# A change to a kernel

A Trainium2 kernel in raw Bass. Each change is traced through the code before it is run; then its result is given, and at the end why.

## The inputs

From the reference program:

~~~python
kernel_name = 'mk_perceiver_d1_seqx_r8_3b9205'
~~~

The reference program's inputs, by name, type and shape:

~~~text
x: float32 [32, 64, 512]
ctx_4096: float32 [32, 128, 512]
L0_xattn_Wq_d: float32 [512, 64]
L0_xattn_W_qk: float32 [64, 512]
L0_xattn_Wkv_d: float32 [512, 32]
L0_xattn_Wv_u: float32 [32, 512]
L0_attn_Wqkv: float32 [512, 384]
L0_attn_bqkv: float32 [384]
L0_attn_Wo: float32 [128, 512]
L0_attn_bo: float32 [512]
L0_ffn_weight: float32 [512, 512]
L0_ffn_hadamard: float32 [512, 512]
~~~

## The kernel

This version passes the check below. Parts that the changes do not touch are left out, as marked.

~~~python
from contextlib import ExitStack
import numpy as np
import concourse.bass as bass
from concourse import mybir
F32 = mybir.dt.float32
BF16 = mybir.dt.bfloat16
ALU = mybir.AluOpType
ACT = mybir.ActivationFunctionType
AX = mybir.AxisListType
P = 128
B, SQ, SKV, E = 32, 64, 128, 512
PAIRS = B // 2
EC = E // P
NH, LAT = 16, 32
LQ = E // 8
D2 = E // 4
# ... lines 17 to 22 stand in the diff
            return ctx.enter_context(nc.sbuf_tensor(name, shape, dt))
        def sem(name):
            return ctx.enter_context(nc.semaphore(name))
        wq_raw = sb("wq_raw", [P, EC, LQ])
        wq_c = sb("wq_c", [P, EC, LQ])
        wkv4 = sb("wkv4", [P, EC, 4, LAT])
        wqk2 = sb("wqk2", [P, E])
        wv_bd = sb("wv_bd", [P, EC, P])
        wqkv_s = sb("wqkv_s", [P, EC, 3 * D2])
        b_qkv = sb("b_qkv", [P, 3])
        wo_s = sb("wo_s", [P, E])
# ... lines 34 to 40 left out
        tern_t = sb("tern_t", [P, EC, E], BF16)
# ... lines 42 to 46 left out
        scale_row = sb("scale_row", [P, E])
        ident = sb("ident", [P, P])
        ident_b = sb("ident_b", [P, P], BF16)
        mean_w = sb("mean_w", [P, P])
        power = sb("power", [P, 1])
        score_scale = sb("score_scale", [P, 1])
        xt = sb("xt", [P, 2, EC, P])
        ct = sb("ct", [P, 2, EC, 2 * SKV])
        xr = sb("xr", [P, 2, E])
        stat1 = sb("stat1", [P, 6])
        mv1 = sb("mv1", [P, 2])
        var1 = sb("var1", [P, 1])
        rstd1 = sb("rstd1", [P, 1])
        rstd1_d = sb("rstd1_d", [P, 2])
        cq = sb("cq", [P, P])
        ckv_t = sb("ckv_t", [P, 2, SKV])
        q_t = sb("q_t", [P, 2, EC, SQ])
        ckv_n = sb("ckv_n", [P, 2, LAT + 1])
        mx = sb("mx", [P, 2, 8])
        prob = sb("prob", [P, 2, 8, SKV])
        prob_t = sb("prob_t", [P, 2, 8, P])
        rsum = sb("rsum", [P, 2, 8, 1])
        u_n = sb("u_n", [P, NH * LAT])
        u_t = sb("u_t", [P, EC, P])
        x2 = sb("x2", [P, E])
        stat2 = sb("stat2", [P, 6])
        mv2 = sb("mv2", [P, 2])
        aux2 = sb("aux2", [P, 2])
        rstd2 = sb("rstd2", [P, 1])
        x2n = sb("x2n", [P, E])
        x2b = sb("x2b", [P, E])
        x2t = sb("x2t", [P, EC, P])
        q2 = sb("q2", [P, P])
        k2 = sb("k2", [P, P])
        v2 = sb("v2", [P, P])
        mx2 = sb("mx2", [P, 1])
        s2s = sb("s2s", [P, SQ])
        p2 = sb("p2", [P, P])
        sum2 = sb("sum2", [P, 1])
        rsum2 = sb("rsum2", [P, 1])
        p2t = sb("p2t", [P, P])
        o2t = sb("o2t", [P, P])
        x3 = sb("x3", [P, 2, E])
        stat3 = sb("stat3", [P, 6])
        mv3 = sb("mv3", [P, 2])
        aux3 = sb("aux3", [P, 2])
        rstd3 = sb("rstd3", [P, 1])
        x3n = sb("x3n", [P, E])
        x3t = sb("x3t", [P, EC, P])
        amax = sb("amax", [P, 1])
        qscale = sb("qscale", [P, 1])
        qinv = sb("qinv", [P, 1])
        z = sb("z", [P, E])
        qi = sb("qi", [P, E], BF16)
        qi_t = sb("qi_t", [P, EC, P], BF16)
        prod = sb("prod", [P, E])
        res = sb("res", [P, 2, E])
        ps = ctx.enter_context(nc.psum_tensor("ps", [P, 8, 512], F32))
        W0, W1, W2, W3 = 4, 5, 6, 7
        bank0b = ps[:, W0, :].bitcast(BF16)
        qit_bank = ps[:, W3, :].bitcast(BF16)[:, 0:E]
        ld_w = {k: sem("ld_" + k) for k in ("wq", "wkv", "wqk", "wv", "wqkv", "b", "wo", "w", "had")}
        ld_xt = [sem(f"ld_xt{i}") for i in range(2)]
        ld_ct = [sem(f"ld_ct{i}") for i in range(2)]
        ld_xr = [sem(f"ld_xr{i}") for i in range(2)]
        res_free = [sem(f"res_free{i}") for i in range(2)]
# ... lines 113 to 119 left out
        made = {k: sem("made_" + k) for k in names}
        read = {k: sem("read_" + k) for k in names}
        pt_made, pt_read = sem("pt_made"), [sem("pt_read_act"), sem("pt_read_dve")]
        done = {k: sem("done_" + k) for k in (
            "stat1", "mv1", "var1", "rstd1", "rstd1d", "mx", "exp", "rsum", "stat2", "mv2", "aux2", "rstd2", "x2n",
            "x2b", "mx2", "s2s", "exp2", "rsum2", "stat3", "mv3", "aux3", "rstd3", "x3n", "amax", "qscale", "qinv", "z",
            "qi", "res")}
        def after(eng, s, pair, per=1):
            if isinstance(pair, int) and pair < 0:
                return
            eng.wait_ge(s, (pair + 1) * per)
# ... lines 131 to 141 left out
        def pt_copy(eng, copy, a, g):
            eng.wait_ge(pt_made, a * 4 + g + 1)
            after(eng, made["u"], a - 1)
            return copy(prob_t[:, g // 2, 4 * (g % 2):4 * (g % 2) + 4, :],
                        ps[:, g, :].rearrange("p (i t) -> p i t", i=4))
        block = ctx.enter_context(nc.Block())
        @block.sync
        def _(sp):
# ... lines 150 to 161 left out
            for r in range(4):
                sp.dma_start(wkv4[:, :, r, :], wkv_d.rearrange("(c p) n -> p c n", p=P)).then_inc(ld_w["wkv"], 16)
            for r in range(2):
                sp.dma_start(wqk2[64 * r:64 * r + 64, :], w_qk).then_inc(ld_w["wqk"], 16)
            load(1, 1)
            sp.wait_ge(zero_wv, 1)
            for r in range(4):
                sp.dma_start(wv_bd[32 * r:32 * r + 32, :, 32 * r:32 * r + 32],
                             wv_u.rearrange("l (c r d) -> l c r d", c=EC, r=4)[:, :, r, :]).then_inc(ld_w["wv"], 16)
            sp.dma_start(w_rows[:], weight.rearrange("(c p) n -> p c n", p=P)).then_inc(ld_w["w"], 16)
            for s in range(3):
                sp.dma_start(b_qkv[:, s:s + 1], bqkv.rearrange("(s p o) -> s p o", p=P, o=1)[s]).then_inc(ld_w["b"], 16)
            sp.dma_start(bo_row[:], bo.rearrange("(o n) -> o n", o=1).to_broadcast([P, E])).then_inc(ld_w["b"], 16)
            sp.dma_start(wo_s[:], wo).then_inc(ld_w["wo"], 16)
            sp.dma_start(wqkv_s[:], wqkv.rearrange("(c p) n -> p c n", p=P)).then_inc(ld_w["wqkv"], 16)
            sp.dma_start(had_s[:], hadamard.rearrange("(c p) n -> p c n", p=P)).then_inc(ld_w["had"], 16)
            load(2, 0)
            load(3, 1)
            with sp.Fori(2, PAIRS // 2) as j:
# ... lines 181 to 184 left out
            for p in range(PAIRS - 4, PAIRS):
                store(p, p % 2)
            for par in range(2):
                sp.wait_ge(res_free[par], 16 * (1 + PAIRS // 2))
        @block.gpsimd
        def _(pool):
            nc.gpsimd.memset(mean_w[:], 1.0 / E).then_inc(consts_set, 1)
            nc.gpsimd.memset(power[:], -0.5).then_inc(consts_set, 1)
            nc.gpsimd.memset(score_scale[:], float(LAT) ** -0.5).then_inc(consts_set, 1)
            nc.gpsimd.memset(ckv_n[:], 1.0).then_inc(consts_set, 1)
            nc.gpsimd.memset(wv_bd[:], 0.0).then_inc(zero_wv, 1)
            nc.gpsimd.memset(ident[:], 0.0).then_inc(ident_set, 1)
            nc.gpsimd.memset(ident_b[:], 0.0).then_inc(ident_set, 1)
            nc.gpsimd.memset(p2[:], 0.0).then_inc(consts_set, 1)
            pool.wait_ge(ident_set, 2)
            for m in (ident, ident_b):
                nc.gpsimd.affine_select(out=m[:], in_=m[:], compare_op=ALU.not_equal, fill=1.0, base=0,
                                        pattern=[[-1, P]], channel_multiplier=1).then_inc(ident_set, 1)
# ... lines 203 to 315 stand in the diff
            V = nc.vector
            dve.wait_ge(mean_made, 1)
            V.tensor_tensor(wq_c[:], wq_raw[:], ps[:, W0, 0:LQ].unsqueeze(1).to_broadcast([P, EC, LQ]),
                            ALU.subtract).then_inc(wq_ready, 1)
            dve.wait_ge(ld_w["w"], 16)
            V.tensor_reduce(w_abs[:], w_rows[:], AX.X, ALU.add, apply_absolute_value=True).then_inc(wabs_done, 1)
            dve.wait_ge(wabs_done, 1)
            V.tensor_scalar(w_scale[:], w_abs[:], 1.0 / E, FLOOR, ALU.mult, ALU.max).then_inc(wscale_done, 1)
            dve.wait_ge(wscale_done, 1)
            V.tensor_scalar(w_half[:], w_scale[:], 0.5, None, ALU.mult)
            V.tensor_scalar(w_nhalf[:], w_scale[:], -0.5, None, ALU.mult).then_inc(whalf_done, 1)
            V.tensor_copy(w_wide[:], w_scale[:].unsqueeze(2).to_broadcast([P, EC, P])).then_inc(wide_done, 1)
            dve.wait_ge(whalf_done, 1)
            for c in range(EC):
                if c:
                    dve.wait_ge(tern_done, c)
                V.tensor_scalar(w_neg[:], w_rows[:, c, :], w_nhalf[:, c:c + 1], None, ALU.is_lt).then_inc(neg_done, 1)
                dve.wait_ge(neg_done, c + 1)
                V.scalar_tensor_tensor(tern[:, c, :], w_rows[:, c, :], w_half[:, c:c + 1], w_neg[:], ALU.is_gt,
                                       ALU.subtract).then_inc(tern_done, 1)
            dve.wait_ge(ld_w["b"], 64)
            V.tensor_copy(bv_wide[:], b_qkv[:, 2:3].to_broadcast([P, P])).then_inc(bvw_done, 1)
            for c in range(EC):
                dve.wait_ge(ternt_made, c + 1)
                V.tensor_copy(tern_t[:, c, :], bank0b[:, 0:E] if c % 2 == 0 else ps[:, W1, :].bitcast(BF16)[:, 0:E])\
                    .then_inc(ternt_read, 1)
            dve.wait_ge(row_made, 1)
            V.tensor_copy(scale_row[:], ps[:, W2, :]).then_inc(row_read, 1)
            dve.wait_ge(cb_made, 1)
            V.tensor_tensor(const_row[:], ps[:, W3, :], bo_row[:], ALU.add).then_inc(const_ready, 1)
            def stats(src, stat, mv, aux, key, pair):
                V.bn_stats(stat[:], src).then_inc(done["stat" + key], 1)
                dve.wait_ge(ld_w["w"], 16)
                after(dve, done["stat" + key], pair)
                V.bn_aggr(mv[:], stat[:]).then_inc(done["mv" + key], 1)
                after(dve, done["mv" + key], pair)
# ... lines 352 to 441 stand in the diff
            pe.wait_ge(consts_set, 5)
            pe.wait_ge(ld_w["wq"], 16)
            for c in range(EC):
                mm = pe.matmul(ps[:, W0, 0:LQ], mean_w[:], wq_raw[:, c, :], start=(c == 0), stop=(c == EC - 1))
            mm.then_inc(mean_made, 1)
            pe.wait_ge(ident_set, 4)
            pe.wait_ge(wq_ready, 1)
            for c in range(EC):
                pe.wait_ge(tern_done, EC)
                if c >= 2:
                    pe.wait_ge(ternt_read, c - 1)
                bank = bank0b if c % 2 == 0 else ps[:, W1, :].bitcast(BF16)
                for o in range(EC):
                    mm = pe.transpose(bank[:, o * P:(o + 1) * P], tern[:, o, c * P:(c + 1) * P], ident_b[:])
                mm.then_inc(ternt_made, 1)
            pe.wait_ge(wide_done, 1)
            for o in range(EC):
                mm = pe.matmul(ps[:, W2, o * P:(o + 1) * P], w_wide[:, o, :], ident[:], start=True, stop=True)
            mm.then_inc(row_made, 1)
            pe.wait_ge(bvw_done, 1)
            pe.wait_ge(ld_w["wo"], 16)
            pe.matmul(ps[:, W3, :], bv_wide[:], wo_s[:], start=True, stop=True).then_inc(cb_made, 1)
            pe.wait_ge(ternt_read, EC)
            pe.wait_ge(row_read, 1)
# ... lines 466 to 527 stand in the diff
                        mm = pe.matmul(ps[:, r, 256 * bb + P * h:256 * bb + P * h + P],
                                       q_t[g, bb, 2 * h:2 * h + 2, :].rearrange("p c q -> p (c q)"),
# ... lines 530 to 641 stand in the diff
    import concourse.bacc as bacc
    from concourse.bass_utils import run_bass_kernel_spmd
    x = np.asarray(x)
    cx = np.asarray(ctx_4096)
    x_rows = np.ascontiguousarray(x.reshape(PAIRS, P, E))
    x_cols = np.ascontiguousarray(x.reshape(PAIRS, P, EC, P).transpose(0, 3, 2, 1))
    ctx_cols = np.ascontiguousarray(cx.reshape(PAIRS, 2 * SKV, EC, P).transpose(0, 3, 2, 1))
    named = [("x_rows", x_rows), ("x_cols", x_cols), ("ctx_cols", ctx_cols), ("wq_d", L0_xattn_Wq_d),
             ("w_qk", L0_xattn_W_qk), ("wkv_d", L0_xattn_Wkv_d), ("wv_u", L0_xattn_Wv_u), ("wqkv", L0_attn_Wqkv),
             ("bqkv", L0_attn_bqkv), ("wo", L0_attn_Wo), ("bo", L0_attn_bo), ("weight", L0_ffn_weight),
# ... lines 652 to 658 left out
    args.append(nc.dram_tensor("y", (PAIRS, P, E), F32, kind="ExternalOutput").ap())
    perceiver_kernel(nc, *args)
    r = run_bass_kernel_spmd(nc, [arrays], core_ids=[0])
    return r.results[0]["y"].reshape(B, SQ, E)
~~~

## The check

Each version is built for the chip and then run in the instruction-level simulator with its race detector on. The run must end, and the outputs must be finite and agree with the reference within bounds. A version can fail by a data race, a semaphore race, a deadlock, NaN or inf, wrong values, a read of memory that it has not written, or a refusal by the build. The simulator fills memory that was never written with NaN and refuses most reads of bytes that still belong to an earlier tile.

## Change 1, to the kernel above

~~~diff
--- before.py
+++ after.py
@@ -17,6 +17,7 @@
 EPS = 1e-5
 ROUND = 1.5 * 2.0 ** 23
 QMAX, QMIN, FLOOR = 7.0, -8.0, 1e-5
+PT_ACT, PT_DVE = (0, 1, 2), (3,)
 def perceiver_kernel(nc, x_rows, x_cols, ctx_cols, wq_d, w_qk, wkv_d, wv_u, wqkv, bqkv, wo, bo, weight, hadamard, out):
     with ExitStack() as ctx:
         def sb(name, shape, dt=F32):
@@ -203,113 +204,115 @@
             pool.wait_ge(consts_set, 5)
             for par in range(2):
                 nc.gpsimd.memset(res[:, par, 0:1], 0.0).then_inc(res_free[par], 16)
-            def body(n, k, par, A, Bp, C1, C2):
-                a, b, d = n, n - 1, n - 3
-                if A:
-                    after(pool, done["var1"], a)
-                    after(pool, done["rstd1d"], a - 1)
+            def body(n, k, par, has_n, has_n1, has_n2, has_n3):
+                n1, n2, n3 = n - 1, n - 2, n - 3
+                if has_n2:
+                    after(pool, done["aux3"], n2)
+                    after(pool, made["x3t"], n2 - 1)
+                    nc.gpsimd.tensor_tensor(rstd3[:], aux3[:, 0:1], power[:], ALU.pow).then_inc(done["rstd3"], 1)
+                    pool.wait_ge(consts_set, 5)
+                    after(pool, done["rstd3"], n2)
+                    nc.gpsimd.tensor_scalar(x3n[:], x3[:, par], aux3[:, 1:2], rstd3[:], ALU.add, ALU.mult)\
+                        .then_inc(done["x3n"], 1)
+                if has_n:
+                    after(pool, done["var1"], n)
+                    after(pool, done["rstd1d"], n - 1)
                     nc.gpsimd.tensor_tensor(rstd1[:], var1[:], power[:], ALU.pow).then_inc(done["rstd1"], 1)
-                    after(pool, done["rstd1"], a)
-                    after(pool, done["exp"], a - 1, 2)
+                    after(pool, done["rstd1"], n)
+                    after(pool, done["exp"], n - 1, 2)
                     for bb in range(2):
                         for half in range(2):
                             rows = slice(64 * bb, 64 * bb + 64)
                             last = nc.gpsimd.tensor_tensor(rstd1_d[64 * half:64 * half + 64, bb:bb + 1],
                                                            rstd1[rows, :], score_scale[rows, :], ALU.mult)
                     last.then_inc(done["rstd1d"], 1)
-                    after(pool, done["rstd1d"], a)
-                if Bp:
-                    after(pool, done["aux2"], b)
-                    after(pool, made["x2t"], b - 1)
+                    after(pool, done["rstd1d"], n)
+                if has_n3:
+                    after(pool, read["int"], n3)
+                    pool.wait_ge(res_free[1 - par], (k - 1 if par == 0 else k) * 16)
+                    nc.gpsimd.tensor_tensor(res[:, 1 - par], prod[:], x3[:, 1 - par], ALU.add).then_inc(done["res"], 1)
+                if has_n1:
+                    after(pool, done["aux2"], n1)
+                    after(pool, made["x2t"], n1 - 1)
                     nc.gpsimd.tensor_tensor(rstd2[:], aux2[:, 0:1], power[:], ALU.pow).then_inc(done["rstd2"], 1)
                     pool.wait_ge(consts_set, 5)
-                    after(pool, done["rstd2"], b)
+                    after(pool, done["rstd2"], n1)
                     nc.gpsimd.tensor_scalar(x2n[:], x2[:], aux2[:, 1:2], rstd2[:], ALU.add, ALU.mult)\
                         .then_inc(done["x2n"], 1)
-                    if isinstance(b, int) and b == 0:
+                    if isinstance(n1, int) and n1 == 0:
                         pool.wait_ge(const_ready, 1)
-                    after(pool, read["wo"], b - 1)
+                    after(pool, read["wo"], n1 - 1)
                     nc.gpsimd.tensor_tensor(x2b[:], x2[:], const_row[:], ALU.add).then_inc(done["x2b"], 1)
-                if C2:
-                    after(pool, read["int"], d)
-                    pool.wait_ge(res_free[1 - par], (k - 1 if par == 0 else k) * 16)
-                    nc.gpsimd.tensor_tensor(res[:, 1 - par], prod[:], x3[:, 1 - par], ALU.add).then_inc(done["res"], 1)
-                if Bp:
-                    after(pool, done["aux3"], b)
-                    after(pool, made["x3t"], b - 1)
-                    nc.gpsimd.tensor_tensor(rstd3[:], aux3[:, 0:1], power[:], ALU.pow).then_inc(done["rstd3"], 1)
-                    pool.wait_ge(consts_set, 5)
-                    after(pool, done["rstd3"], b)
-                    nc.gpsimd.tensor_scalar(x3n[:], x3[:, 1 - par], aux3[:, 1:2], rstd3[:], ALU.add, ALU.mult)\
-                        .then_inc(done["x3n"], 1)
             pipeline(pool, body)
         @block.scalar
         def _(act):
             def copy(dst, src):
                 return nc.scalar.activation(dst, src, ACT.Copy)
-            def exp_b(a, bb):
-                act.wait_ge(read["s"], a * 2 + 1 + bb)
+            def exp_a(n, bb):
+                act.wait_ge(read["s"], n * 2 + 1 + bb)
                 nc.scalar.activation(prob[:, bb], prob[:, bb], ACT.Exp, scale=rstd1_d[:, bb:bb + 1])\
                     .then_inc(done["exp"], 1)
-            def body(n, k, par, A, Bp, C1, C2):
-                a, b, c = n, n - 1, n - 2
-                if A:
-                    after(act, made["cq"], a)
-                    after(act, made["qt"], a - 1)
-                    copy(cq[:], ps[:, W0, 0:P]).then_inc(read["cq"], 1)
-                if Bp:
-                    after(act, made["ut"], b)
-                    after(act, made["xo"], b - 1)
-                    copy(u_t[:], ps[:, W1, :].rearrange("p (c t) -> p c t", c=EC)).then_inc(read["ut"], 1)
-                if A:
-                    after(act, made["ckvt"], a)
-                    after(act, made["s"], a - 1)
-                    copy(ckv_t[:], ps[:, W2, 0:2 * SKV].rearrange("p (b k) -> p b k", b=2)).then_inc(read["ckvt"], 1)
-                    after(act, made["qt"], a)
-                    copy(q_t[:], ps[:, W1, :].rearrange("p (c b q) -> p b c q", c=EC, b=2)).then_inc(read["qt"], 1)
-                    after(act, made["ckvn"], a)
-                    after(act, made["u"], a - 1)
+            def body(n, k, par, has_n, has_n1, has_n2, has_n3):
+                n1, n2 = n - 1, n - 2
+                if has_n:
+                    after(act, made["cq"], n)
+                    after(act, made["qt"], n - 1)
+                    copy(cq[:], ps[:, W2, 0:P]).then_inc(read["cq"], 1)
+                if has_n2:
+                    after(act, made["p2t"], n2)
+                    after(act, made["o2t"], n2 - 1)
+                    copy(p2t[:], ps[:, W1, 0:P]).then_inc(read["p2t"], 1)
+                    after(act, made["o2t"], n2)
+                    after(act, made["wo"], n2 - 1)
+                    copy(o2t[:], ps[:, W2, 0:P]).then_inc(read["o2t"], 1)
+                if has_n:
+                    after(act, made["ckvt"], n)
+                    after(act, made["s"], n - 1)
+                    copy(ckv_t[:], ps[:, W0, 0:2 * SKV].rearrange("p (b k) -> p b k", b=2)).then_inc(read["ckvt"], 1)
+                if has_n1:
+                    for g in PT_ACT:
+                        pt_copy(act, copy, n1, g).then_inc(pt_read[0], 1)
+                if has_n:
+                    after(act, made["qt"], n)
+                    copy(q_t[:], ps[:, W2, :].rearrange("p (c b q) -> p b c q", c=EC, b=2)).then_inc(read["qt"], 1)
+                    after(act, made["ckvn"], n)
+                    after(act, made["u"], n - 1)
                     copy(ckv_n[:, :, 0:LAT], ps[:, W2, 0:2 * LAT].rearrange("p (b l) -> p b l", b=2))\
                         .then_inc(read["ckvn"], 1)
-                if Bp:
-                    after(act, made["x2t"], b)
-                    after(act, made["qkv"], b - 1)
-                    copy(x2t[:], ps[:, W3, :].rearrange("p (c t) -> p c t", c=EC)).then_inc(read["x2t"], 1)
-                    after(act, made["qkv"], b)
-                    if isinstance(b, int) and b == 0:
+                if has_n1:
+                    after(act, made["ut"], n1)
+                    after(act, made["xo"], n1 - 1)
+                    copy(u_t[:], ps[:, W0, :].rearrange("p (c t) -> p c t", c=EC)).then_inc(read["ut"], 1)
+                if has_n2:
+                    after(act, made["x3t"], n2)
+                    after(act, made["had"], n2 - 1)
+                    copy(x3t[:], ps[:, W1, :].rearrange("p (c t) -> p c t", c=EC)).then_inc(read["x3t"], 1)
+                if has_n1:
+                    after(act, made["x2t"], n1)
+                    after(act, made["qkv"], n1 - 1)
+                    copy(x2t[:], ps[:, W2, :].rearrange("p (c t) -> p c t", c=EC)).then_inc(read["x2t"], 1)
+                if has_n:
+                    after(act, done["rstd1d"], n)
+                    exp_a(n, 0)
+                if has_n1:
+                    after(act, made["qkv"], n1)
+                    if isinstance(n1, int) and n1 == 0:
                         act.wait_ge(ld_w["b"], 64)
-                    after(act, made["s2"], b - 1)
-                    after(act, made["o2t"], b - 1)
+                    after(act, made["s2"], n1 - 1)
+                    after(act, made["o2t"], n1 - 1)
                     nc.scalar.activation(q2[:], ps[:, W0, 0:P], ACT.Identity, bias=b_qkv[:, 0:1])
                     nc.scalar.activation(k2[:], ps[:, W0, P:2 * P], ACT.Identity, bias=b_qkv[:, 1:2])
                     copy(v2[:], ps[:, W0, 2 * P:3 * P]).then_inc(read["qkv"], 1)
-                if C1:
-                    after(act, made["x3t"], c)
-                    after(act, made["had"], c - 1)
-                    copy(x3t[:], ps[:, W1, :].rearrange("p (c t) -> p c t", c=EC)).then_inc(read["x3t"], 1)
-                if Bp:
-                    after(act, done["s2s"], b)
-                    after(act, made["p2t"], b - 1)
-                    after(act, done["rsum2"], b - 1)
+                    after(act, done["s2s"], n1)
+                    after(act, made["p2t"], n1 - 1)
+                    after(act, done["rsum2"], n1 - 1)
                     for bb in range(2):
                         h = slice(64 * bb, 64 * bb + 64)
                         last = nc.scalar.activation(p2[h, h], s2s[h, :], ACT.Exp, scale=float(D2) ** -0.5,
                                                     accum_out=sum2[h, :])
                         last.then_inc(done["exp2"], 1)
-                    after(act, made["p2t"], b)
-                    after(act, made["o2t"], b - 1)
-                    copy(p2t[:], ps[:, W1, 0:P]).then_inc(read["p2t"], 1)
-                if A:
-                    after(act, done["rstd1d"], a)
-                    exp_b(a, 0)
-                if Bp:
-                    after(act, made["o2t"], b)
-                    after(act, made["wo"], b - 1)
-                    copy(o2t[:], ps[:, W2, 0:P]).then_inc(read["o2t"], 1)
-                if A:
-                    exp_b(a, 1)
-                    for g in range(3):
-                        pt_copy(act, copy, a, g).then_inc(pt_read[0], 1)
+                if has_n:
+                    exp_a(n, 1)
             pipeline(act, body)
         @block.vector
         def _(dve):
@@ -352,90 +355,95 @@
                 after(dve, done["x" + key + "n"], pair - 1)
                 V.tensor_scalar(aux[:, 1:2], mv[:, 0:1], -1.0, None, ALU.mult)
                 V.tensor_scalar(aux[:, 0:1], mv[:, 1:2], EPS, None, ALU.add).then_inc(done["aux" + key], 1)
-            def body(n, k, par, A, Bp, C1, C2):
-                a, b, c, d = n, n - 1, n - 2, n - 3
-                if Bp:
-                    u = ps[:, W1:W2 + 1, 0:8 * (LAT + 1)].rearrange("p b (h l) -> p b h l", h=8)
-                    after(dve, made["u"], b)
-                    V.reciprocal(rsum[:], u[:, :, :, LAT:LAT + 1]).then_inc(done["rsum"], 1)
-                    after(dve, done["rsum"], b)
-                    after(dve, made["ut"], b - 1)
-                    V.tensor_tensor(u_n[:].rearrange("p (b h l) -> p b h l", b=2, h=8), u[:, :, :, 0:LAT],
-                                    rsum[:].to_broadcast([P, 2, 8, LAT]), ALU.mult).then_inc(read["u"], 1)
-                if C2:
-                    after(dve, made["qit"], d)
-                    after(dve, made["int"], d - 1)
+            def body(n, k, par, has_n, has_n1, has_n2, has_n3):
+                n1, n2, n3 = n - 1, n - 2, n - 3
+                if has_n2:
+                    after(dve, done["exp2"], n2, 2)
+                    after(dve, read["wo"], n2 - 1)
+                    V.reciprocal(rsum2[:], sum2[:]).then_inc(done["rsum2"], 1)
+                if has_n3:
+                    after(dve, made["had"], n3)
+                    V.tensor_reduce(amax[:], ps[:, W3, :], AX.X, ALU.max, apply_absolute_value=True)\
+                        .then_inc(done["amax"], 1)
+                    after(dve, done["amax"], n3)
+                    after(dve, read["int"], n3 - 1)
+                    V.tensor_scalar(qscale[:], amax[:], FLOOR, 1.0 / QMAX, ALU.max, ALU.mult)\
+                        .then_inc(done["qscale"], 1)
+                    after(dve, done["qscale"], n3)
+                    V.reciprocal(qinv[:], qscale[:]).then_inc(done["qinv"], 1)
+                    after(dve, done["qinv"], n3)
+                    V.tensor_scalar(z[:], ps[:, W3, :], qinv[:], ROUND, ALU.mult, ALU.add).then_inc(read["had"], 1)
+                    after(dve, read["had"], n3)
+                    after(dve, made["qit"], n3 - 1)
+                    V.tensor_scalar(qi[:], z[:], ROUND, QMAX, ALU.subtract, ALU.min).then_inc(done["qi"], 1)
+                if has_n2:
+                    after(dve, made["wo"], n2)
+                    after(dve, done["rsum2"], n2)
+                    after(dve, done["x2b"], n2)
+                    after(dve, done["res"], n2 - 2)
+                    V.scalar_tensor_tensor(x3[:, par], ps[:, W1, :], rsum2[:], x2b[:], ALU.mult, ALU.add)\
+                        .then_inc(read["wo"], 1)
+                if has_n1:
+                    for g in PT_DVE:
+                        pt_copy(dve, V.tensor_copy, n1, g).then_inc(pt_read[1], 1)
+                if has_n3:
+                    after(dve, made["qit"], n3)
+                    after(dve, made["int"], n3 - 1)
                     V.tensor_scalar(qi_t[:], qit_bank.rearrange("p (c t) -> p c t", c=EC), QMIN, None, ALU.max)\
                         .then_inc(read["qit"], 1)
-                if A:
-                    after(dve, made["cq"], a)
+                if has_n2:
+                    after(dve, read["wo"], n2)
+                    stats(x3[:, par], stat3, mv3, aux3, "3", n2)
+                if has_n:
+                    after(dve, made["cq"], n)
                     dve.wait_ge(ld_xr[par], (k + 1) * 16)
                     V.bn_stats(stat1[:], xr[:, par]).then_inc(done["stat1"], 1)
                     dve.wait_ge(ld_w["wq"], 16)
-                    after(dve, done["stat1"], a)
+                    after(dve, done["stat1"], n)
                     V.bn_aggr(mv1[:], stat1[:]).then_inc(done["mv1"], 1)
-                    after(dve, done["mv1"], a)
-                    after(dve, done["rstd1"], a - 1)
+                    after(dve, done["mv1"], n)
+                    after(dve, done["rstd1"], n - 1)
                     V.tensor_scalar(var1[:], mv1[:, 1:2], EPS, None, ALU.add).then_inc(done["var1"], 1)
-                if Bp:
-                    after(dve, made["xo"], b)
-                    after(dve, done["x2b"], b - 1)
-                    V.tensor_tensor(x2[:], ps[:, W3, :], xr[:, 1 - par], ALU.add).then_inc(read["xo"], 1)
-                    after(dve, read["xo"], b)
-                    stats(x2[:], stat2, mv2, aux2, "2", b)
-                if C2:
-                    after(dve, made["int"], d)
-                    after(dve, done["res"], d - 1)
-                    V.scalar_tensor_tensor(prod[:], ps[:, W0, :], qscale[:], scale_row[:], ALU.mult, ALU.mult)\
+                if has_n1:
+                    u = ps[:, W0:W1 + 1, 0:8 * (LAT + 1)].rearrange("p b (h l) -> p b h l", h=8)
+                    after(dve, made["u"], n1)
+                    V.reciprocal(rsum[:], u[:, :, :, LAT:LAT + 1]).then_inc(done["rsum"], 1)
+                    after(dve, done["rsum"], n1)
+                    after(dve, made["ut"], n1 - 1)
+                    V.tensor_tensor(u_n[:].rearrange("p (b h l) -> p b h l", b=2, h=8), u[:, :, :, 0:LAT],
+                                    rsum[:].to_broadcast([P, 2, 8, LAT]), ALU.mult).then_inc(read["u"], 1)
+                if has_n3:
+                    after(dve, made["int"], n3)
+                    after(dve, done["res"], n3 - 1)
+                    V.scalar_tensor_tensor(prod[:], ps[:, W3, :], qscale[:], scale_row[:], ALU.mult, ALU.mult)\
                         .then_inc(read["int"], 1)
-                if Bp:
-                    after(dve, made["s2"], b)
-                    V.tensor_reduce(mx2[:], ps[:, W2, 0:SQ], AX.X, ALU.max).then_inc(done["mx2"], 1)
-                    after(dve, done["mx2"], b)
-                    after(dve, done["exp2"], b - 1, 2)
-                    V.tensor_scalar(s2s[:], ps[:, W2, 0:SQ], mx2[:], None, ALU.subtract).then_inc(done["s2s"], 1)
-                if A:
-                    after(dve, made["s"], a)
-                    for bb in range(2):
-                        s_b = ps[:, 0:4, 256 * bb:256 * bb + 256].rearrange("p r (h k) -> p r h k", h=2)
-                        V.tensor_reduce(mx[:, bb].rearrange("p (r h) -> p r h", r=4), s_b, AX.X, ALU.max)\
-                            .then_inc(done["mx"], 1)
-                        dve.wait_ge(done["mx"], a * 2 + 1 + bb)
-                        if bb == 0:
-                            after(dve, pt_made, a - 1, 4)
-                        V.tensor_tensor(prob[:, bb].rearrange("p (r h) k -> p r h k", r=4), s_b,
-                                        mx[:, bb].rearrange("p (r h o) -> p r h o", r=4, o=1)
-                                        .to_broadcast([P, 4, 2, SKV]), ALU.subtract).then_inc(read["s"], 1)
-                if Bp:
-                    after(dve, done["exp2"], b, 2)
-                    V.reciprocal(rsum2[:], sum2[:]).then_inc(done["rsum2"], 1)
-                if C1:
-                    after(dve, made["had"], c)
-                    V.tensor_reduce(amax[:], ps[:, W3, :], AX.X, ALU.max, apply_absolute_value=True)\
-                        .then_inc(done["amax"], 1)
-                    after(dve, done["amax"], c)
-                    after(dve, read["int"], d)
-                    V.tensor_scalar(qscale[:], amax[:], FLOOR, 1.0 / QMAX, ALU.max, ALU.mult)\
-                        .then_inc(done["qscale"], 1)
-                    after(dve, done["qscale"], c)
-                    V.reciprocal(qinv[:], qscale[:]).then_inc(done["qinv"], 1)
-                    after(dve, done["qinv"], c)
-                    V.tensor_scalar(z[:], ps[:, W3, :], qinv[:], ROUND, ALU.mult, ALU.add).then_inc(read["had"], 1)
-                    after(dve, read["had"], c)
-                    after(dve, made["qit"], c - 1)
-                    V.tensor_scalar(qi[:], z[:], ROUND, QMAX, ALU.subtract, ALU.min).then_inc(done["qi"], 1)
-                if Bp:
-                    after(dve, made["wo"], b)
-                    after(dve, done["rsum2"], b)
-                    after(dve, done["x2b"], b)
-                    after(dve, done["res"], b - 2)
-                    V.scalar_tensor_tensor(x3[:, 1 - par], ps[:, W0, :], rsum2[:], x2b[:], ALU.mult, ALU.add)\
-                        .then_inc(read["wo"], 1)
-                if A:
-                    pt_copy(dve, V.tensor_copy, a, 3).then_inc(pt_read[1], 1)
-                if Bp:
-                    after(dve, read["wo"], b)
-                    stats(x3[:, 1 - par], stat3, mv3, aux3, "3", b)
+                if has_n1:
+                    after(dve, made["xo"], n1)
+                    after(dve, done["x2b"], n1 - 1)
+                    V.tensor_tensor(x2[:], ps[:, W2, :], xr[:, 1 - par], ALU.add).then_inc(read["xo"], 1)
+                    after(dve, read["xo"], n1)
+                    stats(x2[:], stat2, mv2, aux2, "2", n1)
+                def less_max(bb):
+                    s_b = ps[:, 0:4, 256 * bb:256 * bb + 256].rearrange("p r (h k) -> p r h k", h=2)
+                    V.tensor_reduce(mx[:, bb].rearrange("p (r h) -> p r h", r=4), s_b, AX.X, ALU.max)\
+                        .then_inc(done["mx"], 1)
+                    if bb == 0:
+                        after(dve, pt_made, n - 1, 4)
+                    dve.wait_ge(done["mx"], n * 2 + 1 + bb)
+                    V.tensor_tensor(prob[:, bb].rearrange("p (r h) k -> p r h k", r=4), s_b,
+                                    mx[:, bb].rearrange("p (r h o) -> p r h o", r=4, o=1)
+                                    .to_broadcast([P, 4, 2, SKV]), ALU.subtract).then_inc(read["s"], 1)
+                if has_n:
+                    after(dve, made["s"], n)
+                    less_max(0)
+                if has_n1:
+                    after(dve, made["s2"], n1)
+                    V.tensor_reduce(mx2[:], ps[:, W1, 0:SQ], AX.X, ALU.max).then_inc(done["mx2"], 1)
+                    after(dve, done["mx2"], n1)
+                    after(dve, done["exp2"], n1 - 1, 2)
+                    V.tensor_scalar(s2s[:], ps[:, W1, 0:SQ], mx2[:], None, ALU.subtract).then_inc(done["s2s"], 1)
+                if has_n:
+                    less_max(1)
             pipeline(dve, body)
         @block.tensor
         def _(pe):
@@ -466,62 +474,14 @@
             pe.wait_ge(const_ready, 1)
             for key, count in (("wkv", 4), ("wqk", 2), ("wv", 4)):
                 pe.wait_ge(ld_w[key], 16 * count)
-            def body(n, k, par, A, Bp, C1, C2):
-                a, b, c, d = n, n - 1, n - 2, n - 3
-                if A:
-                    pe.wait_ge(ld_xt[par], (k + 1) * 16)
-                    after(pe, read["wo"], b - 1)
-                    for i in range(2):
-                        for t in range(2):
-                            ch = 2 * t + i
-                            mm = pe.matmul(ps[64 * t:64 * t + 64, W0, 0:P], wq_c[:, ch, :], xt[:, par, ch, :],
-                                           start=(i == 0), stop=(i == 1))
-                    mm.then_inc(made["cq"], 1)
-                if C2:
-                    after(pe, done["qi"], d)
-                    for ch in range(EC):
-                        mm = pe.transpose(qit_bank[:, ch * P:(ch + 1) * P], qi[:, ch * P:(ch + 1) * P], ident_b[:])
-                    mm.then_inc(made["qit"], 1)
-                if Bp:
-                    after(pe, read["u"], b)
-                    for ch in range(EC):
-                        mm = pe.transpose(ps[:, W1, ch * P:(ch + 1) * P], u_n[:, ch * P:(ch + 1) * P], ident[:])
-                    mm.then_inc(made["ut"], 1)
-                if A:
-                    pe.wait_ge(ld_ct[par], (k + 1) * 16)
-                    for ch in range(EC):
-                        mm = pe.matmul(ps[:, W2, 0:2 * SKV], wkv4[:, ch].rearrange("p r l -> p (r l)"),
+            def body(n, k, par, has_n, has_n1, has_n2, has_n3):
+                n1, n2, n3 = n - 1, n - 2, n - 3
+                def latents(chunks):
+                    for ch in chunks:
+                        mm = pe.matmul(ps[:, W0, 0:2 * SKV], wkv4[:, ch].rearrange("p r l -> p (r l)"),
                                        ct[:, par, ch, :], start=(ch == 0), stop=(ch == EC - 1))
-                    mm.then_inc(made["ckvt"], 1)
-                if Bp:
-                    after(pe, read["ut"], b)
-                    after(pe, read["qit"], d)
-                    for ch in range(EC):
-                        mm = pe.matmul(ps[:, W3, ch * P:(ch + 1) * P], u_t[:, ch, :], wv_bd[:, ch, :], start=True,
-                                       stop=True)
-                    mm.then_inc(made["xo"], 1)
-                if C2:
-                    after(pe, read["qit"], d)
-                    if A:
-                        after(pe, read["cq"], a)
-                    else:
-                        after(pe, read["wo"], b - 1 if Bp else PAIRS - 1)
-                    for ch in range(EC):
-                        mm = pe.matmul(ps[:, W0, :], qi_t[:, ch, :], tern_t[:, ch, :], start=(ch == 0),
-                                       stop=(ch == EC - 1))
-                    mm.then_inc(made["int"], 1)
-                if A:
-                    after(pe, read["cq"], a)
-                    after(pe, read["ut"], b)
-                    for ch in range(EC):
-                        mm = pe.matmul(ps[:, W1, ch * P:(ch + 1) * P], wqk2[:, ch * P:(ch + 1) * P], cq[:],
-                                       start=True, stop=True)
-                    mm.then_inc(made["qt"], 1)
-                    pe.wait_ge(ident_set, 4)
-                    after(pe, read["ckvt"], a)
-                    for bb in range(2):
-                        mm = pe.transpose(ps[:, W2, bb * LAT:(bb + 1) * LAT], ckv_t[0:LAT, bb, :], ident[0:LAT, 0:LAT])
-                    mm.then_inc(made["ckvn"], 1)
+                    if EC - 1 in chunks:
+                        mm.then_inc(made["ckvt"], 1)
                 def scores(bb, h):
                     for r in range(4):
                         g = slice(32 * r, 32 * r + 32)
@@ -530,112 +490,156 @@
                                        ckv_t[g, bb, :], start=True, stop=True)
                     if bb and h:
                         mm.then_inc(made["s"], 1)
-                def qkv(s):
-                    for ch in range(EC):
-                        w, xc = wqkv_s[:, ch, s * P:(s + 1) * P], x2t[:, ch, :]
-                        mm = pe.matmul(ps[:, W0, s * P:(s + 1) * P], w if s < 2 else xc, xc if s < 2 else w,
-                                       start=(ch == 0), stop=(ch == EC - 1))
-                    if s == 2:
-                        mm.then_inc(made["qkv"], 1)
-                if A:
-                    after(pe, read["qt"], a)
-                    after(pe, pt_read[0], a - 1, 3)
-                    after(pe, pt_read[1], a - 1)
-                    scores(0, 0)
-                if Bp:
-                    after(pe, done["x2n"], b)
-                    after(pe, read["xo"], b)
-                    for ch in range(EC):
-                        mm = pe.transpose(ps[:, W3, ch * P:(ch + 1) * P], x2n[:, ch * P:(ch + 1) * P], ident[:])
-                    mm.then_inc(made["x2t"], 1)
-                if A:
-                    scores(0, 1)
-                if Bp:
-                    after(pe, read["x2t"], b)
-                    if C2:
-                        after(pe, read["int"], d)
-                    elif A:
-                        after(pe, read["cq"], a)
-                    if isinstance(b, int) and b == 0:
-                        pe.wait_ge(ld_w["wqkv"], 16)
-                    qkv(0)
-                    qkv(1)
-                if A:
-                    scores(1, 0)
-                if Bp:
-                    qkv(2)
-                if A:
-                    scores(1, 1)
-                if C1:
-                    after(pe, done["x3n"], c)
-                    if A:
-                        after(pe, read["qt"], a)
-                    elif Bp:
-                        after(pe, read["ut"], b)
-                    for ch in range(EC):
-                        mm = pe.transpose(ps[:, W1, ch * P:(ch + 1) * P], x3n[:, ch * P:(ch + 1) * P], ident[:])
-                    mm.then_inc(made["x3t"], 1)
-                if Bp:
-                    after(pe, read["qkv"], b)
-                    if A:
-                        after(pe, read["ckvn"], a)
-                    for bb in range(2):
-                        h = slice(64 * bb, 64 * bb + 64)
-                        mm = pe.matmul(ps[h, W2, 0:SQ], q2[:, h], k2[:, h], start=True, stop=True)
-                    mm.then_inc(made["s2"], 1)
                 def had(ch):
                     mm = pe.matmul(ps[:, W3, :], x3t[:, ch, :], had_s[:, ch, :], start=(ch == 0), stop=(ch == EC - 1))
                     if ch == EC - 1:
                         mm.then_inc(made["had"], 1)
-                if C1:
-                    after(pe, read["x3t"], c)
-                    if Bp:
-                        after(pe, read["x2t"], b)
-                    else:
-                        after(pe, read["qit"], d)
-                    if isinstance(c, int) and c == 0:
-                        pe.wait_ge(ld_w["had"], 16)
-                    had(0)
-                    had(1)
-                if Bp:
-                    after(pe, done["exp2"], b, 2)
-                    if C1:
-                        after(pe, read["x3t"], c)
-                    elif A:
-                        after(pe, read["qt"], a)
+                def weighted(ch):
+                    for r in range(4):
+                        col = (4 * (ch % 2) + r) * (LAT + 1)
+                        for bb in range(2):
+                            mm = pe.matmul(ps[64 * bb:64 * bb + 64, W0 + ch // 2, col:col + LAT + 1],
+                                           prob_t[:, bb, 2 * r + ch // 2, 64 * (ch % 2):64 * (ch % 2) + 64],
+                                           ckv_n[:, bb, :], start=True, stop=True)
+                    if ch == EC - 1:
+                        mm.then_inc(made["u"], 1)
+                def integers(ch):
+                    mm = pe.matmul(ps[:, W3, :], qi_t[:, ch, :], tern_t[:, ch, :], start=(ch == 0), stop=(ch == EC - 1))
+                    if ch == EC - 1:
+                        mm.then_inc(made["int"], 1)
+                if has_n:
+                    pe.wait_ge(ld_xt[par], (k + 1) * 16)
+                    after(pe, read["x2t"], n2)
+                    if isinstance(n, int) and n == 1:
+                        after(pe, read["ckvn"], n1)
+                    for i in range(2):
+                        for t in range(2):
+                            ch = 2 * t + i
+                            mm = pe.matmul(ps[64 * t:64 * t + 64, W2, 0:P], wq_c[:, ch, :], xt[:, par, ch, :],
+                                           start=(i == 0), stop=(i == 1))
+                    mm.then_inc(made["cq"], 1)
+                if has_n2:
+                    after(pe, done["exp2"], n2, 2)
                     pe.transpose(ps[:, W1, 0:P], p2[:], ident[:]).then_inc(made["p2t"], 1)
-                if C1:
-                    had(2)
-                if Bp:
-                    after(pe, read["p2t"], b)
-                    after(pe, done["s2s"], b)
+                if has_n:
+                    pe.wait_ge(ld_ct[par], (k + 1) * 16)
+                    after(pe, read["qkv"], n2)
+                    latents([0, 1])
+                if has_n2:
+                    after(pe, read["p2t"], n2)
+                    if has_n:
+                        after(pe, read["cq"], n)
                     pe.matmul(ps[:, W2, 0:P], v2[:], p2t[:], start=True, stop=True).then_inc(made["o2t"], 1)
-                if C1:
-                    had(3)
-                if Bp:
-                    after(pe, read["o2t"], b)
-                    pe.matmul(ps[:, W0, :], o2t[:], wo_s[:], start=True, stop=True).then_inc(made["wo"], 1)
-                if A:
-                    after(pe, read["s"], a, 2)
+                if has_n:
+                    latents([2, 3])
+                if has_n2:
+                    after(pe, read["o2t"], n2)
+                    pe.matmul(ps[:, W1, :], o2t[:], wo_s[:], start=True, stop=True).then_inc(made["wo"], 1)
+                if has_n1:
+                    after(pe, read["s"], n1, 2)
                     for g in range(4):
                         if g % 2 == 0:
-                            pe.wait_ge(done["exp"], a * 2 + g // 2 + 1)
+                            pe.wait_ge(done["exp"], n1 * 2 + g // 2 + 1)
                         for i in range(4):
                             mm = pe.transpose(ps[:, g, i * P:(i + 1) * P], prob[:, g // 2, 4 * (g % 2) + i, :], ident[:])
                         mm.then_inc(pt_made, 1)
-                    after(pe, pt_read[0], a, 3)
-                    after(pe, pt_read[1], a)
-                    after(pe, read["ckvn"], a)
-                    after(pe, read["p2t"], b)
-                    after(pe, read["o2t"], b)
-                    for head in range(NH):
-                        ch, r = head // 4, head % 4
-                        col = (head % 8) * (LAT + 1)
-                        for bb in range(2):
-                            mm = pe.matmul(ps[64 * bb:64 * bb + 64, W1 if head < 8 else W2, col:col + LAT + 1],
-                                           prob_t[:, bb, 2 * r + ch // 2, 64 * (ch % 2):64 * (ch % 2) + 64],
-                                           ckv_n[:, bb, :], start=True, stop=True)
-                    mm.then_inc(made["u"], 1)
+                if has_n3:
+                    after(pe, done["qi"], n3)
+                    for ch in range(EC):
+                        mm = pe.transpose(qit_bank[:, ch * P:(ch + 1) * P], qi[:, ch * P:(ch + 1) * P], ident_b[:])
+                    mm.then_inc(made["qit"], 1)
+                if has_n:
+                    after(pe, read["cq"], n)
+                    after(pe, read["o2t"], n2)
+                    for ch in range(EC):
+                        mm = pe.matmul(ps[:, W2, ch * P:(ch + 1) * P], wqk2[:, ch * P:(ch + 1) * P], cq[:],
+                                       start=True, stop=True)
+                    mm.then_inc(made["qt"], 1)
+                if has_n3:
+                    after(pe, read["qit"], n3)
+                    integers(0)
+                if has_n1:
+                    after(pe, pt_read[0], n1, len(PT_ACT))
+                    after(pe, pt_read[1], n1, len(PT_DVE))
+                    after(pe, read["ckvn"], n1)
+                    if has_n:
+                        after(pe, read["ckvt"], n)
+                    after(pe, read["qkv"], n2)
+                    after(pe, read["wo"], n2)
+                for ch in range(EC):
+                    if has_n1:
+                        weighted(ch)
+                    if has_n3 and ch < EC - 1:
+                        integers(ch + 1)
+                if has_n:
+                    pe.wait_ge(ident_set, 4)
+                    after(pe, read["qt"], n)
+                    for bb in range(2):
+                        mm = pe.transpose(ps[:, W2, bb * LAT:(bb + 1) * LAT], ckv_t[0:LAT, bb, :], ident[0:LAT, 0:LAT])
+                    mm.then_inc(made["ckvn"], 1)
+                    after(pe, pt_read[0], n1, len(PT_ACT))
+                    after(pe, pt_read[1], n1, len(PT_DVE))
+                    scores(0, 0)
+                if has_n1:
+                    after(pe, read["u"], n1)
+                    for ch in range(EC):
+                        mm = pe.transpose(ps[:, W0, ch * P:(ch + 1) * P], u_n[:, ch * P:(ch + 1) * P], ident[:])
+                    mm.then_inc(made["ut"], 1)
+                if has_n2:
+                    after(pe, done["x3n"], n2)
+                    for ch in range(EC):
+                        mm = pe.transpose(ps[:, W1, ch * P:(ch + 1) * P], x3n[:, ch * P:(ch + 1) * P], ident[:])
+                    mm.then_inc(made["x3t"], 1)
+                if has_n1:
+                    after(pe, read["ut"], n1)
+                    if has_n:
+                        after(pe, read["ckvn"], n)
+                    after(pe, read["o2t"], n2)
+                    for ch in range(EC):
+                        mm = pe.matmul(ps[:, W2, ch * P:(ch + 1) * P], u_t[:, ch, :], wv_bd[:, ch, :], start=True,
+                                       stop=True)
+                    mm.then_inc(made["xo"], 1)
+                if has_n2:
+                    after(pe, read["x3t"], n2)
+                    after(pe, read["int"], n3)
+                    if isinstance(n2, int) and n2 == 0:
+                        pe.wait_ge(ld_w["had"], 16)
+                    had(0)
+                if has_n:
+                    scores(0, 1)
+                if has_n2:
+                    had(1)
+                if has_n:
+                    scores(1, 0)
+                if has_n2:
+                    had(2)
+                if has_n:
+                    scores(1, 1)
+                if has_n1:
+                    after(pe, done["x2n"], n1)
+                    after(pe, read["xo"], n1)
+                    for ch in range(EC):
+                        mm = pe.transpose(ps[:, W2, ch * P:(ch + 1) * P], x2n[:, ch * P:(ch + 1) * P], ident[:])
+                    mm.then_inc(made["x2t"], 1)
+                if has_n2:
+                    had(3)
+                if has_n1:
+                    after(pe, read["x2t"], n1)
+                    if isinstance(n1, int) and n1 == 0:
+                        pe.wait_ge(ld_w["wqkv"], 16)
+                    for s in range(3):
+                        for ch in range(EC):
+                            w, xc = wqkv_s[:, ch, s * P:(s + 1) * P], x2t[:, ch, :]
+                            mm = pe.matmul(ps[:, W0, s * P:(s + 1) * P], w if s < 2 else xc, xc if s < 2 else w,
+                                           start=(ch == 0), stop=(ch == EC - 1))
+                    mm.then_inc(made["qkv"], 1)
+                    after(pe, read["qkv"], n1)
+                    if has_n2:
+                        after(pe, read["x3t"], n2)
+                    for bb in range(2):
+                        h = slice(64 * bb, 64 * bb + 64)
+                        mm = pe.matmul(ps[h, W1, 0:SQ], q2[:, h], k2[:, h], start=True, stop=True)
+                    mm.then_inc(made["s2"], 1)
             pipeline(pe, body)
 def kernel(x, ctx_4096, L0_xattn_Wq_d, L0_xattn_W_qk, L0_xattn_Wkv_d, L0_xattn_Wv_u, L0_attn_Wqkv, L0_attn_bqkv,
            L0_attn_Wo, L0_attn_bo, L0_ffn_weight, L0_ffn_hadamard):
~~~

### Trace

1. Hunks in order.
- Hunk 1 adds `PT_ACT, PT_DVE = (0, 1, 2), (3,)`.
- Pool hunk: x3n and rstd3 now work on pair n-2 (was n-1) and come first. res for n-3 moves ahead of x2n.
- Scalar hunk: cq read from W2, ckvt from W0, q_t from W2, u_t from W0, x2t from W2. p2t, o2t and the exponent-transposed copies shift one trip later.
- Vector hunk: u in W0:W1, xo in W2, s2 in W1, wo in W1, int in W3. The amax..qi chain moves to n-3, x3 and rsum2 to n-2.
- Tensor hunk: same banks, new order. Scores interleave with had, weighted with integers.
No buffer, semaphore or shape is new. `pipeline` is left out. Its four flags arrive positionally and A/Bp/C1/C2 served n, n-1, n-2, n-3, so the renaming matches.

2. Bank 6 (W2), tensor order in trip n: cq(n), o2t(n-2), qt(n), ckvn(n), xo(n-1), x2t(n-1).
- cq: `after(pe, read["x2t"], n2)`. For n=5 the last content is x2t(3), and the wait is for 4. For n=1 there was no x2t; the content is ckvn(0), closed by `if isinstance(n, int) and n == 1`. For n=0 the setup content was scale_row, closed by `row_read`.
- o2t waits for read cq(n). At n=16 there is no cq; x2t(14) was already waited for before qkv in trip 15.
- qt waits for read cq(n) and o2t(n-2). ckvn waits for read qt(n). xo waits for read ckvn(n), or at n=16 for o2t(14). x2t waits for read xo.
Each overwrite has its reader ahead of it.

3. Bank 4 (W0): ckvt(n), u(n-1) first half, ut(n-1), qkv(n-1).
- latents wait for `read["qkv"], n2`. At n=1 that is -1 and returns; the content is ckvt(0). Was it read? Trip 0 waited `after(pe, read["qt"], n)` before the ckvn transpose, and the scalar queue copies ckv_t before q_t.
- The old `read["ckvt"]` wait before that transpose is gone, so does the transpose read a finished ckv_t? The Trainium skill's PSUM page calls the ScalarE queue strict FIFO, and q2/k2 without increments ahead of v2's increment rely on the same completion order. The q_t increment therefore covers ckv_t.
- weighted waits for read ckvt(n) and qkv(n-2). ut waits for read u. qkv waits for read x2t, whose xo predecessor already waited for read ut.

4. Bank 5 (W1): p2t(n-2), wo(n-2), u second half, x3t(n-2), s2(n-1).
- p2t overwrites s2(n-2). exp2(n-2) follows s2s(n-2), which follows mx2, so both vector reads are over.
- wo waits for read o2t, after read p2t. weighted waits for read wo(n-2). x3t comes after read u(n-1). At n=17 no u exists, but x3n(15) follows x3(15), the reader of wo.
- s2 waits for `read["x3t"], n2`. At n=1 it comes after read u(0).

5. Bank 7 (W3): had(n-3) from the previous trip, then qit, int, had(n-2).
- qit waits for qi(n-3), behind `read["had"]`. integers wait for read qit. had waits for `read["int"], n3`. At n=2 this is negative; only the setup cb was there, and const_ready was awaited.
- The accumulation groups of int and had are interleaved with weighted, scores and x2t, but those write banks 0 to 6. No other start lands in bank 7 within a group, so has_written bits survive. latents [0,1] and [2,3] surround o2t in bank 6 while accumulating in bank 4; also separate.
- At n=18 only has_n3 holds, and the loop still runs integers(1..3) and increments made int.

6. Banks 0-3. pt transposes of n-1 wait for `read["s"], n1, 2` and exp 2(n-1)+1 and +2. scores(0,0) of n waits for pt_read counts 3n and n. At n=4: 12 scalar and 4 vector copies. The scalar engine reads banks 0,1,2 and vector reads 3, so no bank is shared. less_max reads only after all four score blocks (made s).

7. weighted indexing: head=4ch+r; the old column (head%8)*33 equals (4*(ch%2)+r)*33, and the bank is W0+ch//2, matching `u`. The prob_t index is unchanged.

8. SBUF reuse.
- v2: its new write for n-1 waits for made o2t(n-2), issued earlier that trip. q2/k2 wait for made s2(n-2). p2 waits for p2t(n-2); sum2 waits for rsum2(n-2), first in the vector body.
- x2b(n-1) waits for read wo(n-2). x2 waits for x2b(n-2).
- x3[:, par] for n-2 has the parity of n; its former occupant n-4 is closed by `done["res"], n2 - 2`. res reads 1-par for n-3, correct parity.
- qscale waits for read int(n-4); qi for qit(n-4); z's old reader lies behind made qit(n-4), awaited in the previous trip.
- prob_t copies of n-1 wait for made u(n-2). ckv_n(n) waits for made u(n-1), and weighted precedes ckvn on tensor. ckv_t waits for made s(n-1).
- mv3 rewritten: x2b(n-2) from pool follows its wait on aux3(n-3). x3 is read by stats after read wo.

9. Is there a cyclic wait in a steady trip?
- Tensor reaches pt after scalar copies cq, p2t, o2t; none needs pt. Scalar pt copies then free weighted. Vector needs had(n-3), wo(n-2), then pt bank 3, then qit; tensor issues them in that order. integers(0) needs qi_t, which lies before u in vector order.
- x3n needs aux3, behind qi_t only. xo needs scalar u_t, behind ckvn. had(0) needs scalar x3t, whose transpose precedes xo, and vector prod, before x2. x2n needs aux2, and pool's earlier res needs only prod and res_free.
- Scalar exp_a(n,0) needs less_max(0), which needs scores(1,1), issued before x2t. Vector s2s needs qkv copies, after exp_a(n,0). exp2 precedes exp_a(n,1), and less_max(1) follows s2s. Every edge goes forward.

10. Could sync traffic stall it? `load` and the loop's four lines are left out. The loads' possible releases (cq, ckvt, xo) and res keep the same pair per trip, and the res_free constant is unchanged for n-3. Nothing printed introduces a new dependency.

11. Epilogue vector: n=16 handles n-1=15, n=17 x3(15), n=18 had(15), qi, int and prod, from which pool makes res(15). All pairs finish.

12. Weighing: no fault found. The riskiest access is the first latents write at n=1 over ckvt(0), closed by `after(pe, read["qt"], n)` in trip 0 with scalar order. The remaining doubt lies in the unseen `pipeline` and load lines. The forecast is a pass.

Verdict before the run: it passes the check (chance of passing: 88 in 100).

### Result

The version passed the check.

## Why change 1 passed

A near version failed with a data race:

~~~text
PsumBankConflict: PSUM bank conflict (core 0): PE WRITE(ps) and the earlier Activation READ(ps) both use PSUM bank 6, partitions 0-31, and nothing orders them: the earlier instruction is Activation instruction #4 and engine PE is only synchronized with Activation instructions through #3.
Prior Instruction I-373 : ACT Activation wait:S[made_ckvn]>=1 out=[dt.float32@ckv_n_set:[[66, 128], [33, 2], [1, 32]]] in=[dt.float32@ps_set+3072:[[4096, 128], [1, 64]], 0, 1, 0] func=ActivationFunctionType.Copy  update:S[read_ckvn]++1
[cut]
~~~

From that version to this one:

~~~diff
--- before.py
+++ after.py
@@ -511,4 +511,6 @@
                     pe.wait_ge(ld_xt[par], (k + 1) * 16)
                     after(pe, read["x2t"], n2)
+                    if isinstance(n, int) and n == 1:
+                        after(pe, read["ckvn"], n1)
                     for i in range(2):
                         for t in range(2):
~~~

The easiest place to break is bank 6 (`W2`) at n == 1. In trip 0 its last content is ckvn(0), written by the transposes into `ps[:, W2, bb * LAT:(bb + 1) * LAT]` and read by the scalar copy into `ckv_n`. The next write there is cq(1), into `ps[64 * t:64 * t + 64, W2, 0:P]`. From n == 2 on, `after(pe, read["x2t"], n2)` covers the last reader. At n == 1, n2 is -1, so `after` returns without waiting. The other trip-0 waits reach only `read["qt"]`, the scalar copy just before the ckvn copy. The line that keeps order is `after(pe, read["ckvn"], n1)` under `if isinstance(n, int) and n == 1`.

The near version lacks exactly those two lines. Its message names that reader: I-373 waits `made_ckvn>=1`, reads 64 columns of bank 6 and increments `read_ckvn`, while PE is synchronized only through Activation instruction #3. Trip 0's scalar order is cq, ckvt, q_t, ckvn, so #3 is the q_t copy and #4 the ckvn copy. The cut message does not print the PE write; it is likely the first cq(1) matmul. The deciding rule comes from the message and the PSUM page: two engines on one bank and quadrant must be ordered.

On a chip. No chip run of this version is shown, and a pass in the simulator leaves that open.

The trace in hindsight. The forecast was right. Step 2 decided it: it found that at n=1 no x2t precedes, named ckvn(0) as the content and quoted the guard, which the near version's failure confirms. Step 12 ranked the first latents write at n=1 as riskiest, but the near version shows the cq(1) write into bank 6 was the one needing its own guard. Step 4 is right about s2 at n=1: n2 is -1 there, no x3t exists yet, and the earlier wait for read u(0) closes bank 5. Step 10 rested on left-out load and loop lines, and step 12 named the unseen `pipeline` and load lines as the remaining doubt; the pass settles both doubts for the simulator.

To carry over. When a reordered pipeline reuses a PSUM bank, list the bank's last reader for each first trip where an `after` wait gets a negative pair and returns, and find the separate wait that covers that reader.
